# A change to a kernel

A Trainium2 kernel in raw Bass. Each change is traced through the code before it is run; then its result is given, and at the end why.

## The inputs

From the reference program:

~~~python
kernel_name = 'mk_gnn_preln_d4_gnn_r32_72e0b2'
~~~

The reference program's inputs, by name, type and shape:

~~~text
x: float32 [3125, 128]
src: int32 [53125]
dst: int32 [53125]
edge_attr_64: float32 [53125, 64]
edge_type_20: int32 [53125]
edge_weight: float32 [53125]
L0_gnn_W1: float32 [192, 128]
L0_gnn_b1: float32 [128]
L0_gnn_W2: float32 [128, 128]
L0_gnn_b2: float32 [128]
L0_gnn_U1: float32 [256, 128]
L0_gnn_c1: float32 [128]
L0_gnn_U2: float32 [128, 128]
L0_gnn_c2: float32 [128]
L1_gnn_W: float32 [128, 128]
L1_gnn_b: float32 [128]
L1_gnn_bn_gamma: float32 [128]
L1_gnn_bn_beta: float32 [128]
L1_gnn_ln_gamma: float32 [128]
L1_gnn_ln_beta: float32 [128]
L2_gnn_relation_embed: float32 [20, 128]
L3_gnn_qkv_w: float32 [384, 128]
L3_gnn_qkv_b: float32 [384]
L3_gnn_out_w: float32 [128, 128]
L3_gnn_out_b: float32 [128]
~~~

## The kernel

This version passes the check below. Parts that the changes do not touch are left out, as marked.

~~~python
from contextlib import ExitStack, contextmanager
import concourse.bass as bass
from concourse import mybir
F32 = mybir.dt.float32
BF16 = mybir.dt.bfloat16
I32 = mybir.dt.int32
ALU = mybir.AluOpType
ACT = mybir.ActivationFunctionType
AX = mybir.AxisListType
P = 128
BIG = 1.0e30
PART = 2
PARTS = 10
# ... lines 14 to 16 left out
ROW = 68
def program(nc, x_in, src, dst, attr, etype, eweight, W1, b1, W2, b2, U1, c1, U2, c2, gW, gb, bn_g, bn_b,
            ln_g, ln_b, rel, qkv_w, qkv_b, out_w, out_b, out):
    N, D = x_in.shape
    E, A = attr.shape
    NREL = rel.shape[0]
    WN = 125
    NW = N // WN
    EJ = E // WN
    HEADS = 8
    HD = D // HEADS
    PER_TURN = PART * PARTS
    T = -(-((E + NW * (P - 1)) // P) // PER_TURN) * PER_TURN
    TURNS = T // PER_TURN
# ... lines 31 to 37 stand in the diff
    by_window = lambda ap: ap.rearrange("(w p) d -> p w d", p=WN)
    by_lane = lambda ap: ap.rearrange("(l t) c -> l t c", l=P)
    outer = ExitStack()
    def keep(name, shape, dt=F32):
        return outer.enter_context(nc.sbuf_tensor(name, shape, dt))
    @contextmanager
    def stage(title):
# ... lines 45 to 47 left out
            def sb(name, shape, dt=F32):
                return ctx.enter_context(nc.sbuf_tensor(f"{title}_{name}", shape, dt))
# ... lines 50 to 52 left out
    def pipeline(eng, steps):
        furthest = max(ahead for ahead, _ in steps)
        peeled = -(-furthest // PARTS)
        def straight(parts):
            for at in parts:
                for ahead, f in steps:
                    if 0 <= at + ahead < NQ:
                        f((at + ahead) // PARTS, (at + ahead) % PARTS)
        straight(range(-furthest, 0))
        with eng.Fori(0, TURNS - peeled) as g:
            for p in range(PARTS):
                for ahead, f in steps:
                    f(g + (p + ahead) // PARTS, (p + ahead) % PARTS)
        straight(range((TURNS - peeled) * PARTS, NQ))
# ... lines 67 to 84 left out
    with outer:
        PS = outer.enter_context(nc.psum_tensor("PS", [P, 8 * 512], F32))
        def bank(b, parts, cols, at=0):
            return PS[0:parts, b * 512 + at:b * 512 + at + cols]
# ... lines 89 to 91 left out
        H = keep("H", [WN, NW, D])
# ... lines 93 to 102 left out
        iota = keep("iota", [P, P])
        iota1 = keep("iota1", [P, P])
        dmeta = keep("dmeta", [P, T + PER_TURN, 4])
        smeta = keep("smeta", [P, T + PER_TURN, 4])
# ... lines 107 to 126 left out
        with stage("places") as (sb, sem):
            raw = sb("raw", [P, 4, D])
            relraw = sb("relraw", [96, D])
            relpart = sb("relpart", [96, 2, D])
            keys = sb("keys", [WN, 3, EJ], I32)
            wts = sb("wts", [WN, EJ])
            ZT = 8
            zeros = sb("zeros", [P, ZT * ROW])
            lower = sb("lower", [P, P])
            wcol = sb("wcol", [WN, NW])
# ... lines 137 to 143 stand in the diff
            place = sb("place", [WN, 2, EJ], I32)
            small = sb("small", [WN, 10, NW])
            smalli = sb("smalli", [WN, 2, NW], I32)
# ... lines 147 to 160 stand in the diff
            counted, summed = sem("counted"), sem("summed")
            wins, wins_out, wins_in = sem("wins"), sem("wins_out"), sem("wins_in")
            dve_link, placed = sem("dve_link"), sem("placed")
# ... lines 164 to 170 stand in the diff
                    sp.wait_ge(zero_ready, 1)
                    for i, a in enumerate((dst, src, etype)):
                        sp.dma_start(keys[:, i, :], a.rearrange("(p j) -> p j", p=WN)).then_inc(loaded, 16)
                    sp.dma_start(wts[:, :], eweight.rearrange("(p j) -> p j", p=WN)).then_inc(loaded, 16)
# ... lines 175 to 182 stand in the diff
                             (rows1[:, 0, :], b2.unsqueeze(0)), (rows1[:, 1, :], c2.unsqueeze(0)),
                             (rows1[:, 2, :], b1.unsqueeze(0)), (qkvb[:, :], qkv_b.unsqueeze(0)),
                             (c1col[:, :], c1.unsqueeze(1)),
                             (raw[:, 0:3, :], qkv_w.rearrange("(i p) d -> p i d", p=P))]
                    plain += [(relraw[32 * i:32 * i + NREL, :], rel) for i in range(3)]
                    plain += [(vecs[:, i, :], a.partition_broadcast(WN)) for i, a in enumerate((gb, bn_g, bn_b, ln_g, ln_b, out_b))]
                    for o, a in plain:
                        sp.dma_start(o, a).then_inc(weights_in, 16)
                    sp.wait_ge(wins, 2)
                    for i in range(2):
                        sp.dma_start(win_tab[i].rearrange("(p q) -> p q", q=4), wvali[:, i, :]).then_inc(wins_out, 16)
                    sp.wait_ge(wins_out, 32)
                    for i, o in enumerate((off_d, off_s)):
                        sp.dma_start(o[:, :], win_tab[i:i + 1, :]).then_inc(wins_in, 16)
                    sp.wait_ge(wins_in, 32)
                    at = attr.rearrange("(p j) a -> p j a", p=WN)
# ... lines 199 to 213 stand in the diff
                    pool.memset(ones[:, :], 1.0).then_inc(const_made, 1)
                    for t in (iota, iota1):
                        pool.iota(t[:, :], [[1, P]], base=0 if t is iota else 1, channel_multiplier=0,
                                  allow_small_or_imprecise_dtypes=True).then_inc(const_made, 1)
                    pool.iota(wcol[:, :], [[1, NW]], base=0, channel_multiplier=0,
                              allow_small_or_imprecise_dtypes=True).then_inc(const_made, 1)
                    pool.iota(tcol[:, :], [[1, 4]], base=0, channel_multiplier=4,
# ... lines 221 to 232 stand in the diff
                            pool.sem_inc(staged_seen, 1)
# ... lines 234 to 244 stand in the diff
                def _(act):
                    act.wait_ge(turned, 1)
                    act.copy(qkvT[:, :], bank(0, P, 3 * D)).then_inc(turned_out, 1)
                    act.copy(outT[:, :], bank(1, P, D)).then_inc(turned_out, 1)
                    act.wait_ge(placed, 1)
# ... lines 250 to 260 stand in the diff
                @block.tensor
                def _(pe):
                    pe.wait_ge(consts, 2)
                    pe.wait_ge(weights_in, 16 * 24)
                    for i in range(3):
                        nc.tensor.transpose(bank(0, P, D, i * D), raw[:, i, :], ident[:, :])
                    nc.tensor.transpose(bank(1, P, D), raw[:, 3, :], ident[:, :]).then_inc(turned, 1)
                    for k in range(2):
                        pe.wait_ge(counted, k + 1)
# ... lines 270 to 292 stand in the diff
                        for op, bound, sign in ((ALU.is_lt, 0.0, -1.0), (ALU.is_ge, float(WN), 1.0)):
# ... lines 294 to 300 stand in the diff
                        link(v.tensor_tensor_scan(cum[:, :], flat, flat, 0.0, ALU.add, ALU.max))
                        ends, count, tiles, tcum, off = (small[:, i, :] for i in range(5))
                        link(v.tensor_copy(ends, cumw[:, :, EJ - 1]))
                        link(v.tensor_copy(count[:, 0:1], ends[:, 0:1]))
                        v.tensor_tensor(count[:, 1:NW], ends[:, 1:NW], ends[:, 0:NW - 1], ALU.subtract).then_inc(counted, 1)
                        dve.wait_ge(summed, k + 1)
                        total = bank(4 + k, WN, NW)
                        link(v.tensor_scalar(smalli[:, 0, :], total, float(P - 1), None, ALU.add))
                        link(v.tensor_scalar(smalli[:, 1, :], smalli[:, 0, :], 7, None, ALU.arith_shift_right))
                        link(v.tensor_copy(tiles, smalli[:, 1, :]))
                        link(v.tensor_tensor_scan(tcum, tiles, tiles, 0.0, ALU.add, ALU.max))
                        link(v.tensor_tensor(off, tcum, tiles, ALU.subtract))
                        link(v.tensor_scalar(off, off, float(P), -1.0, ALU.mult, ALU.add))
                        link(v.tensor_tensor(off, off, bank(2 + k, WN, NW), ALU.add))
                        link(v.tensor_tensor(off, off, ends, ALU.subtract))
                        link(v.tensor_tensor(off, off, count, ALU.add))
                        link(v.tensor_tensor(cumw, cumw, off.unsqueeze(2).broadcast_to([WN, NW, EJ]), ALU.add))
                        link(v.tensor_tensor(cumw, cumw, onehot[:, :, :], ALU.mult))
                        link(v.tensor_reduce(acc_place, cumw.rearrange("p w j -> p j w"), AX.X, ALU.add))
                        link(v.tensor_copy(ki[:, :], acc_place))
# ... lines 321 to 328 stand in the diff
                        v.tensor_scalar(wvali[:, k, :], wval[:, :], float(NW - 1), float(PITCH), ALU.min,
# ... lines 330 to 335 stand in the diff
                    v.tensor_scalar(ident128[:, :], ident[:, :], float(P), None, ALU.mult)
                    v.tensor_scalar(lane_diag[:, :], ident[:, :], lane[:, 0:1], None, ALU.mult)
# ... lines 338 to 343 stand in the diff
        qm3w = [QM3[:, i, :].rearrange("p (w c) -> p w c", c=PITCH) for i in range(3)]
        scores = keep("scores", [P, T, HEADS])
        def over_windows(col):
            return col.unsqueeze(2).broadcast_to([WN, NW, D])
        def over_nodes(row):
            return row.unsqueeze(1).broadcast_to([WN, NW, D])
        mean, var, std, rstd = (stat[:, i, :] for i in range(4, 8))
        def normalise(dve, link, squared, rooted, n, src_, eps=1e-5):
            v = nc.vector
            link(v.tensor_reduce(mean, src_, AX.X, ALU.add))
            link(v.tensor_scalar(mean, mean, 1.0 / D, None, ALU.mult))
            link(v.tensor_tensor(aux[:, :, :], src_, over_windows(mean), ALU.subtract))
            link(v.tensor_tensor(H[:, :, :], aux[:, :, :], aux[:, :, :], ALU.mult))
            link(v.tensor_reduce(var, H[:, :, :], AX.X, ALU.add))
            v.tensor_scalar(var, var, 1.0 / D, eps, ALU.mult, ALU.add).then_inc(squared, 1)
# ... lines 359 to 368 left out
        def product(title, source, weight, bias, width, prepare, prepare_root, finish, store, at_end=None):
            with stage(title) as (sb, sem):
# ... lines 371 to 374 left out
                picked, turned, turned_out = sem("picked"), sem("turned"), sem("turned_out")
                mixed, finished, stored = sem("mixed"), sem("finished"), sem("stored")
                stride = 256 if width <= 256 else 512
                with nc.Block() as block:
                    @block.vector
                    def _(dve):
                        link = Chain(dve, link_sem)
                        prepare(dve, link, squared, rooted)
                        dve.sem_inc(ready, 1)
                        dve.sem_inc(finished, 1)
# ... lines 385 to 391 left out
                    def _(act):
                        prepare_root(act, squared, rooted)
                        act.wait_ge(ready, 1)
                        with act.Fori(0, NW // BATCH) as g:
                            act.wait_ge(turned, g + 1)
                            act.copy(st[:, :, :], source[:, bass.ds(g * BATCH, BATCH), :]).then_inc(picked, 1)
                            act.wait_ge(turned, g + 2)
                            act.wait_ge(mixed, g + 1)
                            act.copy(hT[:, :, :], banks(0, 256, BATCH, D, WN)).then_inc(turned_out, 1)
                    @block.tensor
                    def _(pe):
                        pe.sem_inc(turned, 1)
                        pe.sem_inc(mixed, 1)
                        with pe.Fori(0, NW // BATCH) as g:
                            pe.wait_ge(picked, g + 1)
                            for i in range(BATCH):
                                last = nc.tensor.transpose(bank(0, D, WN, i * 256), st[:, i, :], ident[0:WN, 0:WN])
# ... lines 409 to 411 left out
                            for i in range(BATCH):
                                o = bank(3, WN, width, i * stride)
                                last = nc.tensor.matmul(o, hT[:, i, :], weight, start=True, stop=bias is None)
                                if bias is not None:
                                    last = nc.tensor.matmul(o, ones[0:1, 0:WN], bias, start=False, stop=True)
# ... lines 417 to 426 left out
        def edge_pass(kind, table, meta, off, name):
            with stage(name) as (sb, sem):
# ... lines 429 to 432 left out
                S = sb("S", [P, PARTS, PART, WN])
# ... lines 434 to 438 left out
                s_ready, turned, turned_out, mixed, used = (sem("s_ready"), sem("turned"), sem("turned_out"),
# ... lines 440 to 444 left out
                    rows = sb("rows", [P, PARTS, PART, ROW])
# ... lines 446 to 459 left out
                WIDTH = {"mlp": D + 2, "gcn": D, "rel": D + 1, "attend": D + HEADS}.get(kind)
# ... lines 461 to 472 left out
                with nc.Block() as block:
                    @block.gpsimd
                    def _(pool):
                        def gather(g, p):
                            pool.wait_ge(idx_ready, part(g, p) + 1)
                            pool.sem_inc(idx_seen, 1)
                            for k in range(PART):
                                pool.indirect_dma_start(
                                    out=gbuf[:, p, k, :], out_offset=None, in_=table,
                                    in_offset=bass.IndirectOffsetOnAxis(ap=slot[:, p, k:k + 1], axis=0)
# ... lines 483 to 485 left out
                    def _(sp):
                        if kind == "mlp":
                            def fetch(g, p):
                                sp.wait_ge(turned, part(g, p) + 1)
                                sp.wait_ge(meta_ready, part(g, p) + 1)
                                sp.dma_start(rows[:, p, :, :], by_src[:, tile(g, p), :]).then_inc(rows_in[p], 16)
                            pipeline(sp, [(0, fetch)])
                    @block.scalar
                    def _(act):
                        if kind != "gcn":
                            act.sem_inc(turned_out, 2)
                        act.sem_inc(made, MSGS)
                        if kind == "mlp":
                            act.sem_inc(meta_ready, PARTS)
                        if kind != "mlp":
                            act.wait_ge(index_made, 1)
                        def pick(g, p):
                            act.wait_ge(rows_free, part(g, p) + 1)
                            if kind == "mlp":
                                act.wait_ge(rows_in[p], g * 16 + 16)
                                act.copy(slot[:, p, :], rows[:, p, :, A]).then_inc(idx_ready, 1)
                            else:
                                act.copy(slot[:, p, :], index[:, tile(g, p)]).then_inc(idx_ready, 1)
                        def pick_meta(g, p):
# ... lines 510 to 513 left out
                            act.copy(mslot[:, p, :, :], m).then_inc(meta_ready, 1)
                        def evacuate(g, p):
# ... lines 516 to 519 left out
                            act.copy(lt[0:parts, p % 2, :, :], turned_at(p, parts) if kind == "mlp" else turned_b(p, parts)).then_inc(turned_out, 1)
                        def relu(g, p):
# ... lines 522 to 525 left out
                            act.copy(hm[:, p % MSGS, :, D], mslot[:, p, :, 2]).then_inc(made, 1)
                        def exponent(g, p):
# ... lines 528 to 530 left out
                            nc.scalar.activation(hm[:, p % MSGS, :, D:D + HEADS], dsc[:, p % MSGS, :, :], ACT.Exp,
                                                 scale=float(HD) ** -0.5).then_inc(made, 1)
                        def save_sorted(g, p):
                            act.wait_ge(mixed, part(g, p) + 3)
                            act.copy(tmeta[:, tile(g, p), :], mixed_at(p, P, 2)).then_inc(used, 1)
                        if kind == "mlp":
                            pipeline(act, [(8, pick), (6, pick_meta), (4, evacuate), (2, relu)])
                        elif kind == "gcn":
                            act.sem_inc(used, PARTS)
                            pipeline(act, [(8, pick), (6, pick_meta), (2, save_sorted)])
# ... lines 541 to 547 stand in the diff
                        if kind == "mlp":
                            pe.sem_inc(turned, PARTS)
                        if kind != "score":
                            pe.sem_inc(released, PARTS)
                        if kind == "rel":
                            pe.wait_ge(cleared, 1)
                        def turn(g, p):
                            q = part(g, p)
                            pe.wait_ge(turned_out, q + 1)
                            if kind == "mlp":
                                pe.wait_ge(rows_in[p], g * 16 + 16)
                                pe.sem_inc(pe_seen, 1)
                            else:
                                pe.wait_ge(s_ready, q + 1)
                            for k in range(PART):
                                if kind == "mlp":
                                    last = nc.tensor.transpose(turned_at(p, A)[:, k, :], rows[:, p, k, 0:A], ident[:, :])
                                elif kind == "rel":
                                    last = nc.tensor.transpose(turned_b(p, 96)[:, k, :], toh[:, p, k, :], ident_b[:, :])
                                else:
                                    last = nc.tensor.transpose(turned_b(p, WN)[:, k, :], Sb[:, p, k, :], ident_b[:, :])
                            last.then_inc(turned, 1)
                        def spread_keys(g, p):
                            pe.wait_ge(turned_out, part(g, p) + 1)
                            pe.wait_ge(meta_ready, part(g, p) + 1)
                            for k in range(PART):
                                o = turned_at(p, P)[:, k, :]
                                nc.tensor.matmul(o, lanes[:, p, k:k + 1].broadcast_to([P, P]), ident128[:, :], start=True, stop=False)
                                last = nc.tensor.matmul(o, ones_b[:, :], lane_diag[:, :], start=False, stop=True)
                            last.then_inc(turned, 1)
                        regs = [pe.alloc_register(f"{name}_pe_window{i}") for i in range(MSGS * PART)]
                        def mix(g, p):
# ... lines 580 to 583 left out
                            pe.wait_ge(turned_out, q + 3)
                            pe.wait_ge(used, q + PARTS - 1)
                            for k in range(PART):
                                lhs = lt[:, p % 2, k, :]
                                if kind == "mlp":
                                    last = nc.tensor.matmul(mixed_at(p, P, D)[:, k, :], lhs[0:A, :], W1b[:, :], start=True, stop=True)
                                elif kind == "rel":
                                    last = nc.tensor.matmul(mixed_at(p, P, D)[:, k, :], lhs[0:96, :], relS[:, :], start=True, stop=True)
                                elif kind == "gcn":
                                    last = nc.tensor.matmul(mixed_at(p, P, 2)[:, k, :], lhs, mslot[:, p, k, 0:2], start=True, stop=True)
                                else:
                                    cols, skip = (D, 0) if kind == "score" else (HEADS, D)
                                    for i in range(3):
                                        last = nc.tensor.matmul(mixed_at(p, P, cols)[:, k, :], lhs[0:WN, :],
                                                                QM3[:, i, bass.ds(at[k] + skip, cols)], start=(i == 0), stop=(i == 2))
                            last.then_inc(mixed, 1)
                        def total(g, p):
# ... lines 601 to 607 left out
                            elif kind == "rel":
                                pe.wait_ge(used, q + PARTS + 1)
                            else:
                                pe.wait_ge(msg_ready, q + PARTS + 1)
                            for k in range(PART):
                                rhs = gbuf[:, p, k, :] if kind == "gcn" else hm[:, p % MSGS, k, 0:WIDTH]
                                last = nc.tensor.matmul(summed_at(p, WIDTH)[:, k, :], S[:, p, k, :], rhs, start=True, stop=True)
# ... lines 615 to 621 stand in the diff
                        if kind != "mlp":
                            v.tensor_copy(index[:, :], meta[:, :, 0]).then_inc(index_made, 1)
                        v.memset(hm[:, :, :, :], 1.0).then_inc(cleared, 1)
                        v.memset(acc[:, :, :], 0.0).then_inc(cleared, 1)
                        dve.wait_ge(cleared, 2)
                        dve.sem_inc(added, 4)
                        if kind != "gcn":
                            dve.sem_inc(used, PARTS)
                        if kind == "gcn":
                            dve.sem_inc(turned_out, 2)
                        if kind == "score":
                            dve.sem_inc(released, PARTS)
                        if kind == "attend":
                            dve.sem_inc(msg_ready, PARTS)
                        def one_hot(g, p):
# ... lines 637 to 641 left out
                            if kind == "gcn":
                                for k in range(PART):
                                    last = v.tensor_scalar(S[:, p, k, :], iota1[:, 0:WN], mslot[:, p, k, 1:2],
                                                           mslot[:, p, k, 2:3], ALU.is_equal, ALU.mult)
                            else:
                                last = v.tensor_tensor((Sb if kind == "score" else S)[:, p, :, :], iota1[:, 0:WN].unsqueeze(1).broadcast_to([P, PART, WN]),
                                                       dl(p).unsqueeze(2).broadcast_to([P, PART, WN]), ALU.is_equal)
                            if kind == "attend":
                                last = v.tensor_tensor(Sb[:, p, :, :], iota1[:, 0:WN].unsqueeze(1).broadcast_to([P, PART, WN]),
                                                       dl(p).unsqueeze(2).broadcast_to([P, PART, WN]), ALU.is_equal)
                            if kind == "rel":
                                last = v.tensor_tensor(toh[:, p, :, :].rearrange("e k (c r) -> e k c r", c=3),
                                                       iota[:, 0:32].unsqueeze(1).unsqueeze(1).broadcast_to([P, PART, 3, 32]),
                                                       mslot[:, p, :, 1:2].unsqueeze(2).broadcast_to([P, PART, 3, 32]), ALU.is_equal)
                            last.then_inc(s_ready, 1)
                        def sort_tile(g, p):
                            q = part(g, p)
                            dve.wait_ge(turned, q + 1)
                            for k in range(PART):
                                last = v.tensor_scalar(below[:, p, k, :], turned_at(p, P)[:, k, :], mslot[:, p, k, 3:4], 0.0,
                                                       ALU.is_lt, ALU.add, accum_out=rank[:, p % 2, k:k + 1])
                            last.then_inc(rank_written, 1)
                            dve.wait_ge(rank_written, q + 1)
                            dve.wait_ge(mixed, q + 1)
                            v.tensor_tensor(lt[:, p % 2, :, :], iota[:, :].unsqueeze(1).broadcast_to([P, PART, P]),
                                            rank[:, p % 2, :].unsqueeze(2).broadcast_to([P, PART, P]),
                                            ALU.is_equal).then_inc(turned_out, 1)
# ... lines 669 to 674 left out
                        def times_relation(g, p):
# ... lines 676 to 679 left out
                            v.tensor_tensor(hm[:, p % MSGS, :, 0:D], mixed_at(p, P, D), gbuf[:, p, :, :], ALU.mult).then_inc(used, 1)
                        def score(g, p):
# ... lines 682 to 684 left out
                            v.tensor_tensor(tmp[:, p % MSGS, :, :], mixed_at(p, P, D), gbuf[:, p, :, :], ALU.mult).then_inc(used, 1)
                            dve.wait_ge(used, q + PARTS + 1)
                            dve.sem_inc(product_done, 1)
# ... lines 688 to 690 left out
                        def shift(g, p):
# ... lines 692 to 694 left out
                            v.tensor_tensor(dsc[:, p % MSGS, :, :], scores[:, tile(g, p), :], mixed_at(p, P, HEADS),
                                            ALU.subtract).then_inc(used, 1)
                        def weigh(g, p):
# ... lines 698 to 700 left out
                            for k in range(PART):
                                last = v.tensor_tensor(
                                    hm[:, p % MSGS, k, 0:D].rearrange("e (h d) -> e h d", h=HEADS),
                                    gbuf[:, p, k, :].rearrange("e (h d) -> e h d", h=HEADS),
                                    hm[:, p % MSGS, k, D:D + HEADS].unsqueeze(2).broadcast_to([P, HEADS, HD]), ALU.mult)
                            last.then_inc(msg_ready, 1)
                        regs = [dve.alloc_register(f"{name}_dve_window{i}") for i in range(MSGS * PART)]
                        at = []
                        def add_up(g, p):
                            q = part(g, p)
                            if p % MSGS == 0:
                                dve.load(regs, off[0:1, bass.ds(g * PER_TURN + p * PART, MSGS * PART)])
                                at[:] = [dve.snap(r, min_val=0, max_val=(NW - 1) * PITCH) for r in regs]
                            dve.wait_ge(released, q + PARTS + 1)
                            for k in range(PART):
                                dve.wait_ge(added, q * 2 + (k + 3))
                                a = acc[:, k, bass.ds(at[p % MSGS * PART + k], WIDTH)]
                                v.tensor_tensor(a, summed_at(p, WIDTH)[:, k, :], a, ALU.add).then_inc(added, 1)
                        pipeline(dve, {"mlp": [(5, one_hot), (2, add_gathered), (0, add_up)],
# ... lines 720 to 726 stand in the diff
            G = MAXG
            R = G * HEADS
            assert ROUNDS * SLOTS * G == T
            with stage("max") as (sb, sem):
                dsel = sb("dsel", [P, SLOTS, 2, G, HEADS])
                dlT = sb("dlT", [R, SLOTS, P])
                first = sb("first", [R, SLOTS, P + 1])
                reset = sb("reset", [R, SLOTS, P])
                best = sb("best", [R, SLOTS, P])
                mrhs = sb("mrhs", [P, SLOTS, G, HEADS + 1])
                S8 = sb("S8", [P, SLOTS, G, WN])
                gap = sb("gap", [WN, SLOTS, G])
                cand = sb("cand", [WN, SLOTS, G, HEADS])
# ... lines 740 to 742 left out
                                                             sem("link"))
# ... lines 744 to 760 left out
                with nc.Block() as block:
                    @block.scalar
                    def _(act):
                        def pick(g, p):
# ... lines 765 to 767 left out
                            act.copy(dsel[:, p, 1, :, :], tmeta[:, t, 1].unsqueeze(2).broadcast_to([P, G, HEADS])).then_inc(picked, 1)
                        def lanes(g, p):
                            act.wait_ge(turned, turn_of(g, p) + 1)
                            act.copy(dlT[:, p, :], turned_at(p, P)).then_inc(dl_out, 1)
                        def unturn(g, p):
                            act.wait_ge(back, turn_of(g, p) + 1)
                            act.copy(mrhs[:, p, :, 0:HEADS], bank(3, P, R).rearrange("e (t h) -> e t h", t=G)).then_inc(back_out, 1)
                        act.wait_ge(cleared, 4)
                        act.sem_inc(back_out, 1)
                        rounds(act, [(3, pick), (2, lanes), (1, unturn)])
                    @block.tensor
                    def _(pe):
                        def turn(g, p):
                            pe.wait_ge(scanned, turn_of(g, p) + 1)
                            pe.sem_inc(pe_seen, 1)
                            pe.wait_ge(picked, turn_of(g, p) + 1)
                            pe.sem_inc(pe_seen, 1)
# ... lines 785 to 793 left out
                        def spread_out(g, p):
# ... lines 795 to 797 left out
                            for i in range(G):
                                last = nc.tensor.matmul(spread_at(p)[:, i * (HEADS + 1):(i + 1) * (HEADS + 1)], S8[:, p, i, :],
# ... lines 800 to 935 left out
            link_sem, squared, rooted, summed = sem("link"), sem("squared"), sem("rooted"), sem("summed")
# ... lines 937 to 993 left out
                link_sem, squared, rooted, stored, done = sem("link"), sem("squared"), sem("rooted"), sem("stored"), sem("done")
# ... lines 995 to 1080 left out
~~~

## The check

Each version is built for the chip and then run in the instruction-level simulator with its race detector on. The run must end, and the outputs must be finite and agree with the reference within bounds. A version can fail by a data race, a semaphore race, a deadlock, NaN or inf, wrong values, a read of memory that it has not written, or a refusal by the build. The simulator fills memory that was never written with NaN and refuses most reads of bytes that still belong to an earlier tile.

## Change 1, to the kernel above

~~~diff
--- before.py
+++ after.py
@@ -31,7 +31,6 @@
     NQ = T // PART
     assert N == NW * WN and E == EJ * WN and D == 128 and A == 64 and NW % 5 == 0
     dst_rows = nc.dram_tensor("dst_rows", (P * T, ROW), F32, kind="Internal").ap()
-    src_rows = nc.dram_tensor("src_rows", (P * T, 4), F32, kind="Internal").ap()
     win_tab = nc.dram_tensor("win_tab", (2, T), I32, kind="Internal").ap()
     tables = [nc.dram_tensor(f"table{i}", (N, D), F32, kind="Internal").ap() for i in range(7)]
     tab_p, tab_h, tab_x0, tab_x1, tab_x2, tab_k, tab_v = tables
@@ -137,7 +136,8 @@
             TQ = T // 4
             tcol = sb("tcol", [TQ, 4])
             onehot = sb("onehot", [WN, NW, EJ], BF16)
-            cum = sb("cum", [WN, NW * EJ])
+            cum_all = sb("cum", [P, NW * EJ])
+            cum = cum_all[0:WN, :]
             cumw = cum[:, :].rearrange("p (w j) -> p w j", j=EJ)
             kf = H[:, :, :].rearrange("p w d -> p (w d)")[:, 0:5 * EJ].rearrange("p (i j) -> p i j", i=5)
             ki = sb("ki", [WN, EJ], I32)
@@ -147,14 +147,22 @@
             wcmp = sb("wcmp", [TQ, 4, NW])
             wval = sb("wval", [TQ, 4])
             wvali = sb("wvali", [TQ, 2, 4], I32)
-            meta = sb("meta", [WN, EJ, 8])
+            meta = sb("meta", [WN, EJ, 9])
             RING = 17
             HALF = [(0, 9), (9, 8)]
             CHUNKS = EJ // RING
             assert CHUNKS * RING == EJ and TQ <= P
             rowbuf = sb("rowbuf", [WN, RING, ROW])
-            smallbuf = sb("smallbuf", [WN, RING, 4])
-            placebuf = sb("placebuf", [WN, 2, RING], I32)
+            smallbuf = sb("smallbuf", [WN, RING, 5])
+            placebuf = sb("placebuf", [WN, RING], I32)
+            tiles_b = sb("tiles_b", [WN, T], BF16)
+            zeros_b = sb("zeros_b", [WN, T], BF16)
+            SLOTS = HALF[0][1]
+            LAG = HALF[1][1]
+            CODE = T + 3 * P
+            assert T <= 512 and SLOTS * CODE <= NW * EJ and NREL <= 32 and N <= 4096
+            spots = onehot[:, :, :].rearrange("p w j -> p (w j)")[:, 0:SLOTS * CODE].rearrange("p (s c) -> p s c", c=CODE)
+            CODE_BANK = (6, 7, 0)
             loaded, zero_ready, zeroed = sem("loaded"), sem("zero_ready"), sem("zeroed")
             const_made, consts = sem("const_made"), sem("consts")
             weights_in, turned, turned_out = sem("weights_in"), sem("turned"), sem("turned_out")
@@ -164,7 +172,7 @@
             attr_in = [sem(f"attr_in{h}") for h in range(2)]
             scattered = [sem(f"scattered{h}") for h in range(2)]
             staged, staged_seen = sem("staged"), sem("staged_seen")
-            smeta_in = sem("smeta_in")
+            spotted, spots_used, decoded_in = sem("spotted"), sem("spots_used"), sem("decoded_in")
             with nc.Block() as block:
                 @block.sync
                 def _(sp):
@@ -175,8 +183,6 @@
                     sp.wait_ge(zero_ready, 1)
                     z = zeros[:, :].unsqueeze(1).broadcast_to([P, T // ZT, ZT * ROW])
                     sp.dma_start(dst_rows.rearrange("(l g t) c -> l g (t c)", l=P, t=ZT), z).then_inc(zeroed, 16)
-                    z = zeros[:, 0:ZT * 4].unsqueeze(1).broadcast_to([P, T // ZT, ZT * 4])
-                    sp.dma_start(src_rows.rearrange("(l g t) c -> l g (t c)", l=P, t=ZT), z).then_inc(zeroed, 16)
                     plain = [(X[:, :, :], by_window(x_in)), (W1a[:, :], W1[0:D, :]), (W1b[:, :], W1[D:D + A, :]),
                              (W2s[:, :], W2), (U1a[:, :], U1[0:D, :]), (U1b[:, :], U1[D:2 * D, :]), (U2s[:, :], U2),
                              (gWs[:, :], gW), (raw[:, 3, :], out_w),
@@ -199,15 +205,13 @@
                     def load(c):
                         for h, (lo, n) in enumerate(HALF):
                             if not isinstance(c, int):
-                                sp.wait_ge(scattered[h], c * (32 * n))
+                                sp.wait_ge(scattered[h], c * (16 * n))
                             sp.dma_start(rowbuf[:, lo:lo + n, 0:A], at[:, bass.ds(c * RING + lo, n), :]).then_inc(attr_in[h], 16)
                     load(0)
                     with sp.Fori(1, CHUNKS) as c:
                         load(c)
                     for h, (lo, n) in enumerate(HALF):
-                        sp.wait_ge(scattered[h], 32 * n * CHUNKS)
-                    sp.dma_start(smeta[:, 0:T, :], by_lane(src_rows)).then_inc(smeta_in, 16)
-                    sp.wait_ge(smeta_in, 16)
+                        sp.wait_ge(scattered[h], 16 * n * CHUNKS)
                     sp.wait_ge(weights_in, 16 * len(plain))
                 @block.gpsimd
                 def _(pool):
@@ -221,12 +225,14 @@
                               allow_small_or_imprecise_dtypes=True).then_inc(const_made, 1)
                     pool.iota(lane[:, :], [[0, 1]], base=0, channel_multiplier=1,
                               allow_small_or_imprecise_dtypes=True).then_inc(const_made, 1)
-                    pool.wait_ge(const_made, 6)
+                    pool.iota(tiles_b[:, :], [[1, T]], base=-(T // 2), channel_multiplier=0,
+                              allow_small_or_imprecise_dtypes=True).then_inc(const_made, 1)
+                    pool.wait_ge(const_made, 7)
                     pool.affine_select(out=ident[:, :], in_=ones[:, :], compare_op=ALU.is_equal, fill=0.0, base=0,
                                        pattern=[[-1, P]], channel_multiplier=1).then_inc(consts, 1)
                     pool.affine_select(out=lower[:, :], in_=ones[:, :], compare_op=ALU.is_gt, fill=0.0, base=0,
                                        pattern=[[1, P]], channel_multiplier=-1).then_inc(consts, 1)
-                    pool.wait_ge(zeroed, 32)
+                    pool.wait_ge(zeroed, 16)
                     def send(c):
                         for h, (lo, n) in enumerate(HALF):
                             pool.wait_ge(staged, c * 2 + (h + 1))
@@ -234,11 +240,10 @@
                             pool.wait_ge(attr_in[h], c * 16 + 16)
                             pool.sem_inc(staged_seen, 1)
                             for j in range(lo, lo + n):
-                                for i, (rows, buf) in enumerate(((dst_rows, rowbuf), (src_rows, smallbuf))):
-                                    pool.indirect_dma_start(
-                                        out=rows, in_=buf[:, j, :], in_offset=None,
-                                        out_offset=bass.IndirectOffsetOnAxis(ap=placebuf[:, i, j:j + 1], axis=0)
-                                    ).then_inc(scattered[h], 16)
+                                pool.indirect_dma_start(
+                                    out=dst_rows, in_=rowbuf[:, j, :], in_offset=None,
+                                    out_offset=bass.IndirectOffsetOnAxis(ap=placebuf[:, j:j + 1], axis=0)
+                                ).then_inc(scattered[h], 16)
                     with pool.Fori(0, CHUNKS) as c:
                         send(c)
                 @block.scalar
@@ -250,11 +255,12 @@
                     def put(c):
                         for h, (lo, n) in enumerate(HALF):
                             if not isinstance(c, int):
-                                act.wait_ge(scattered[h], c * (32 * n))
+                                act.wait_ge(scattered[h], c * (16 * n))
+                                act.wait_ge(spotted, c * RING + (lo + n - RING))
                             j = bass.ds(c * RING + lo, n)
                             act.copy(rowbuf[:, lo:lo + n, A:ROW], meta[:, j, 0:4])
-                            act.copy(smallbuf[:, lo:lo + n, :], meta[:, j, 4:8])
-                            act.copy(placebuf[:, :, lo:lo + n], place[:, :, j]).then_inc(staged, 1)
+                            act.copy(smallbuf[:, lo:lo + n, :], meta[:, j, 4:9])
+                            act.copy(placebuf[:, lo:lo + n], place[:, 0, j]).then_inc(staged, 1)
                     put(0)
                     with act.Fori(1, CHUNKS) as c:
                         put(c)
@@ -270,23 +276,39 @@
                         nc.tensor.matmul(bank(2 + k, WN, NW), lower[0:WN, 0:WN], small[:, 1, :], start=True, stop=True)
                         nc.tensor.matmul(bank(4 + k, P, NW), ones[0:WN, :], small[:, 1, :], start=True,
                                          stop=True).then_inc(summed, 1)
+                    pe.wait_ge(turned_out, 2)
+                    pe.wait_ge(placed, 1)
+                    for i in range(3):
+                        nc.tensor.matmul(bank(CODE_BANK[i], P, T), zeros_b[:, 0:P], zeros_b[:, :], start=True, stop=False)
+                    with pe.Fori(0, CHUNKS) as c:
+                        for s in range(RING):
+                            pe.wait_ge(spotted, c * RING + (s + 1))
+                            spot = spots[:, s % SLOTS, :]
+                            for i in range(3):
+                                last = nc.tensor.matmul(bank(CODE_BANK[i], P, T), spot[:, T + i * P:T + (i + 1) * P],
+                                                        spot[:, 0:T], start=False, stop=False)
+                            last.then_inc(spots_used, 1)
+                    for i in range(3):
+                        last = nc.tensor.matmul(bank(CODE_BANK[i], P, T), zeros_b[:, 0:P], zeros_b[:, :], start=False, stop=True)
+                    last.then_inc(decoded_in, 1)
                 @block.vector
                 def _(dve):
                     link = Chain(dve, dve_link)
                     v = nc.vector
                     v.memset(relraw[:, :], 0.0)
+                    v.memset(zeros_b[:, :], 0.0)
                     v.memset(zeros[:, :], 0.0).then_inc(zero_ready, 1)
                     link(v.memset(meta[:, :, :], 0.0))
                     for m in (dmeta, smeta, tmeta):
                         link(v.memset(m[:, T:T + PER_TURN, :], 0.0))
-                    dve.wait_ge(const_made, 6)
+                    dve.wait_ge(const_made, 7)
                     dve.wait_ge(loaded, 64)
                     link(v.tensor_copy(meta[:, :, 2], wts[:, :]))
-                    link(v.tensor_copy(meta[:, :, 5], keys[:, 2, :]))
                     kv, hi, lo, fix, acc_place = (kf[:, i, :] for i in range(5))
                     for k in range(2):
                         link(v.tensor_copy(kv, keys[:, k, :]))
-                        link(v.tensor_copy(meta[:, :, 4 if k == 0 else 0], kv))
+                        if k == 1:
+                            link(v.tensor_copy(meta[:, :, 0], kv))
                         link(v.tensor_scalar(ki[:, :], kv, 1.0 / WN, None, ALU.mult))
                         link(v.tensor_copy(hi, ki[:, :]))
                         link(v.scalar_tensor_tensor(out=lo, in0=hi, scalar=-float(WN), in1=kv, op0=ALU.mult, op1=ALU.add))
@@ -294,7 +316,18 @@
                             link(v.tensor_scalar(fix, lo, bound, sign, op, ALU.mult))
                             link(v.tensor_tensor(hi, hi, fix, ALU.add))
                             link(v.scalar_tensor_tensor(out=lo, in0=fix, scalar=-float(WN), in1=lo, op0=ALU.mult, op1=ALU.add))
-                        link(v.tensor_scalar(meta[:, :, 1 if k == 0 else 6], lo, 1.0, None, ALU.add))
+                        if k == 0:
+                            link(v.tensor_scalar(meta[:, :, 1], lo, 1.0, None, ALU.add))
+                        else:
+                            link(v.tensor_scalar(fix, lo, 1.0, 32.0, ALU.add, ALU.mult))
+                            link(v.tensor_copy(lo, keys[:, 2, :]))
+                            link(v.tensor_tensor(fix, fix, lo, ALU.add))
+                            link(v.tensor_copy(lo, keys[:, 0, :]))
+                            link(v.scalar_tensor_tensor(out=fix, in0=fix, scalar=4096.0, in1=lo, op0=ALU.mult, op1=ALU.add))
+                            link(v.tensor_copy(place[:, 1, :], fix))
+                            for i, (shift, mask) in enumerate(((16, 255), (8, 255), (0, 255))):
+                                link(v.tensor_scalar(ki[:, :], place[:, 1, :], shift, mask, ALU.arith_shift_right, ALU.bitwise_and))
+                                link(v.tensor_copy(meta[:, :, 6 + i], ki[:, :]))
                         link(v.tensor_tensor(onehot[:, :, :], hi.unsqueeze(1).broadcast_to([WN, NW, EJ]),
                                              wcol[:, :].unsqueeze(2).broadcast_to([WN, NW, EJ]), ALU.is_equal))
                         flat = onehot[:, :, :].rearrange("p w j -> p (w j)")
@@ -321,8 +354,12 @@
                         link(v.tensor_scalar(place[:, k, :], ki[:, :], 7, None, ALU.arith_shift_right))
                         link(v.tensor_copy(fix, place[:, k, :]))
                         link(v.scalar_tensor_tensor(out=lo, in0=fix, scalar=-float(P), in1=acc_place, op0=ALU.mult, op1=ALU.add))
-                        link(v.scalar_tensor_tensor(out=place[:, k, :], in0=lo, scalar=float(T), in1=fix, op0=ALU.mult,
-                                                    op1=ALU.add))
+                        if k == 0:
+                            link(v.scalar_tensor_tensor(out=place[:, 0, :], in0=lo, scalar=float(T), in1=fix, op0=ALU.mult,
+                                                        op1=ALU.add))
+                        else:
+                            link(v.tensor_copy(meta[:, :, 5], lo))
+                            link(v.tensor_scalar(meta[:, :, 4], fix, float(T // 2), None, ALU.subtract))
                         link(v.tensor_tensor(wcmp[:, :, :], tcum[0:TQ, :].unsqueeze(1).broadcast_to([TQ, 4, NW]),
                                              tcol[:, :].unsqueeze(2).broadcast_to([TQ, 4, NW]), ALU.is_le))
                         link(v.tensor_reduce(wval[:, :], wcmp[:, :, :], AX.X, ALU.add))
@@ -330,6 +367,18 @@
                                         ALU.mult).then_inc(wins, 1)
                     dve.wait_ge(wins, 2)
                     dve.sem_inc(placed, 1)
+                    dve.sem_inc(spots_used, LAG)
+                    with dve.Fori(0, CHUNKS) as c:
+                        for h, (lo_, n) in enumerate(HALF):
+                            dve.wait_ge(staged, c * 2 + (h + 1))
+                            for s in range(lo_, lo_ + n):
+                                dve.wait_ge(spots_used, c * RING + (s + 1))
+                                spot = spots[:, s % SLOTS, :]
+                                v.tensor_scalar(spot[:, 0:T], tiles_b[:, :], smallbuf[:, s, 0:1], None, ALU.is_equal)
+                                for i in range(3):
+                                    last = v.tensor_scalar(spot[:, T + i * P:T + (i + 1) * P], iota[0:WN, :], smallbuf[:, s, 1:2],
+                                                           smallbuf[:, s, 2 + i:3 + i], ALU.is_equal, ALU.mult)
+                                last.then_inc(spotted, 1)
                     dve.wait_ge(consts, 2)
                     v.tensor_copy(ones_b[:, :], ones[:, :])
                     v.tensor_copy(ident_b[:, :], ident[:, :])
@@ -338,6 +387,17 @@
                     dve.wait_ge(weights_in, 16 * 24)
                     hi_, rest = relpart[:, 0, :], relpart[:, 1, :]
                     split_parts(link, relraw[:, :], relS, hi_, rest)
+                    code, codei = cum_all[:, 0:T], cum_all[:, T:2 * T].bitcast(I32)
+                    parti = cum_all[:, 2 * T:3 * T].bitcast(I32)
+                    dve.wait_ge(decoded_in, 1)
+                    link(v.tensor_copy(code, bank(CODE_BANK[2], P, T)))
+                    for i, unit in ((1, 256.0), (0, 65536.0)):
+                        link(v.scalar_tensor_tensor(out=code, in0=bank(CODE_BANK[i], P, T), scalar=unit, in1=code,
+                                                    op0=ALU.mult, op1=ALU.add))
+                    link(v.tensor_copy(codei, code))
+                    for i, shift, mask in ((0, 0, 4095), (1, 12, 31), (2, 17, 127)):
+                        link(v.tensor_scalar(parti, codei, shift, mask, ALU.arith_shift_right, ALU.bitwise_and))
+                        link(v.tensor_copy(smeta[:, 0:T, i], parti))
         QM = keep("QM", [WN, NW * PITCH])
         qmw = QM[:, :].rearrange("p (w c) -> p w c", c=PITCH)
         QM3 = keep("QM3", [WN, 3, NW * PITCH], BF16)
@@ -541,7 +601,7 @@
                         elif kind in ("rel", "score"):
                             pipeline(act, [(8, pick), (6, pick_meta), (4, evacuate)])
                         else:
-                            pipeline(act, [(8, pick), (6, pick_meta), (5, evacuate), (3, exponent)])
+                            pipeline(act, [(8, pick), (8, pick_meta), (5, evacuate), (3, exponent)])
                     @block.tensor
                     def _(pe):
                         pe.sem_inc(mixed, 2)
@@ -615,7 +675,7 @@
                             last.then_inc(released, 1)
                         pipeline(pe, {"mlp": [(4, turn), (3, mix), (1, total)], "rel": [(4, turn), (3, mix), (1, total)],
                                       "gcn": [(4, spread_keys), (2, mix), (1, total)], "score": [(4, turn), (3, mix)],
-                                      "attend": [(5, turn), (4, mix), (1, total)]}[kind])
+                                      "attend": [(6, turn), (4, mix), (1, total)]}[kind])
                     @block.vector
                     def _(dve):
                         v = nc.vector
@@ -720,7 +780,7 @@
                                        "gcn": [(5, one_hot), (3, sort_tile), (0, add_up)],
                                        "rel": [(5, one_hot), (2, times_relation), (0, add_up)],
                                        "score": [(5, one_hot), (2, score)],
-                                       "attend": [(5, one_hot), (4, shift), (2, weigh), (0, add_up)]}[kind])
+                                       "attend": [(7, one_hot), (3, shift), (2, weigh), (0, add_up)]}[kind])
         def greatest_scores():
             SLOTS = 5
             ROUNDS = T // MAXG // SLOTS
~~~

### Trace

1. Inventory, in diff order.
 - `src_rows` (DRAM) is removed.
 - `cum` becomes a view of `cum_all` on 128 partitions.
 - `meta` grows to 9 columns, `smallbuf` to 5, `placebuf` loses an axis. `tiles_b`, `zeros_b` and `spots` (over `onehot`) are new, as is `CODE_BANK = (6, 7, 0)`.
 - `smeta_in` gives way to `spotted, spots_used, decoded_in`.
 - SP loses one zero DMA and the `smeta` load; scatter counts go from 32 to 16 per edge.
 - Pool gains one iota (7 counts), waits `zeroed` 16, and sends one indirect DMA per column.
 - ACT's `put` gains a wait on `spotted`.
 - PE gains an accumulating loop, and DVE gains the packing, the spot loop and the decode.
 - In attend, `pick_meta` goes 6→8, `turn` 5→6, `one_hot` 5→7 and `shift` 4→3.

2. Counts after removal. `dst_rows` is the only zero DMA left, so `zeroed` reaches 16. First half: 9 DMAs × 16 = 144 per chunk, and both SP and ACT wait `c * (16 * n)`. Second half: 128 per chunk. Pool makes ones, two iotas, wcol, tcol, lane and tiles_b: seven increments, awaited as 7 by Pool and DVE. These close.

3. Packing. Is the code exact in fp32? The largest is (125·32+31)·4096+4095 = 16515071, below 2^24 = 16777216. The bytes are at most 255, exact in bf16. `tiles_b` runs from -T/2 to T/2-1, at most 256 in magnitude because `T <= 512`, also exact. Does clobbering `lo` hurt? `hi` feeds `onehot` untouched, and `lo` is rewritten from `acc_place` before its next read. `place[:, 1, :]` serves as scratch and is overwritten later by the shift. The shift and mask ops take int32 in and out, which fits the raw-bit mode the Trainium skill describes on its page about DVE scalar operands.

4. Placement. The old row was `lo*T+fix`, that is lane·T+tile, and `by_lane` put it at [lane, tile]. The new matmul has the lane code as stationary [125,128] and the tile one-hot as moving [125,T], giving [128,T] with each slot hit by one edge. Values agree, and unfilled slots are 0 as before.

5. Spot ring. Slots are `s % 9`: s = 0..8 use 0..8, s = 9..16 use 0..7. Edge n waits `spots_used >= n+1` with a credit of 8, so PE has finished edges up to n-8. At c=0, s=9 (n=9), slot 0 was used by edge 0: PE has finished 0 and 1. At c=1, s=0 (n=17), slot 0 was used by edge 9: finished up to 9. Slot 8 comes back after 17 edges. The tightest distance is 8, just covered. PE waits `spotted >= n+1` and increments on the last of its three matmuls. The last edge behaves the same.

6. Can the two increments of `spots_used` meet a wait in either order? DVE's `sem_inc(spots_used, LAG)` precedes its first `spotted`, and PE's first increment waits for that `spotted`. The increments are ordered, so no ambiguity.

7. `smallbuf` reuse. ACT's first half waits `spotted >= 17c-8`, which is 17(c-1)+9: the first nine columns read. The second half waits 17c. `rowbuf` and `placebuf` remain under `scattered`. DVE waits `staged` 2c+h+1, incremented on ACT's third copy. No cycle: ACT needs the previous chunk from DVE and Pool, DVE needs PE up to n-8, and PE needs only DVE's spot n.

8. PSUM. Bank 0 held the QKV transposes; PE waits `turned_out` 2, so ACT has read them. Banks 2 to 5 belong to the count sums. The first matmul per bank has `start=True` over all T columns of 128 partitions, later ones accumulate, and one group is open per bank. The PSUM page of the Trainium skill makes interleaved groups in different banks independent. DVE reads after `decoded_in`, on the last matmul. `zeros_b` is set by DVE long before `placed`, which PE awaits.

9. Storage overlays. `onehot` is last read by linked DVE ops before `wins`, so spots may overwrite it; the assert bounds `SLOTS * CODE`. `code`, `codei` and `parti` lie in `cum_all`, whose last reader is also linked DVE work; each is written on all 128 partitions before being read.

10. Decode. Low byte, then ×256, then ×65536; masks 4095, 31 and 127 give dst, relation and lo+1, the former columns 0, 1, 2. Column 3 of `smeta[:, 0:T]` used to arrive as zero by the DMA. Now only the tail `T:T+PER_TURN` has it. Is column 3 read? `index` takes column 0, and rel uses `mslot[:, p, :, 1:2]`; in the printed lines column 3 of `mslot` is indexed only in gcn's `sort_tile`. The copy `act.copy(mslot[:, p, :, :], m)` may carry it, but `m` and the width of `mslot` are left out. `tmeta` has 2 columns, as `save_sorted` shows, so the width may depend on the pass. This stays open and no fault can be shown from it.

11. Attend, with leads. At DVE step i, `shift` takes i+3, and `mix(i+3)` is PE step i-1. `mix(i+4)` waits `used >= q+9`, meaning shift i+2, DVE step i-1. `exponent(i+3)` follows shift at the same step; `weigh(i+2)` needs an exponent from ACT step i-1. `turn(i+6)` needs one-hot i+6 (DVE step i-1) and evacuate i+4 (ACT step i-1). `one_hot(i+7)` needs metadata from ACT step i-1. S is kept from lead 7 to lead 1, inside 10 slots. The longest lead stays 8, so the peel is unchanged. Some waits are left out, but the printed ones make no cycle.

12. Space: `meta` adds 4·EJ bytes and the two bf16 strips 4·T; the total cannot be formed. Pointer scalars are both fp32, so they share a dtype, as required.

13. Weighing. The ring reuse at distance 8 is the riskiest new access, and `dve.sem_inc(spots_used, LAG)` with the `s + 1` wait closes it. The main remaining risk is an unwritten `smeta` column 3 being copied in the rel pass, a never-written read if it occurs. Printed lines do not establish it, so a pass is the likelier forecast.

Verdict before the run: it passes the check (chance of passing: 62 in 100).

### Result

The version read memory that it had not written, or went out of bounds.

~~~text
RuntimeError: Attempt to read data for sbuf tensor smeta (id: 20) accessed memory that's partially uninitialized
~~~

## Trying a fix

Steps 10 and 13 found it: `smeta` (id: 20) is partially uninitialized because decode fills columns 0 to 2 of `smeta[:, 0:T]`, and the removed DMA supplied column 3. A repair can write that zero column; doing so beside the tail memset covers every later reader.

~~~diff
--- before.py
+++ after.py
@@ -302,4 +302,5 @@
                     for m in (dmeta, smeta, tmeta):
                         link(v.memset(m[:, T:T + PER_TURN, :], 0.0))
+                    link(v.memset(smeta[:, 0:T, 3], 0.0))
                     dve.wait_ge(const_made, 7)
                     dve.wait_ge(loaded, 64)
~~~

With the memset, all four columns of `smeta[:, 0:T]` are written before the stage ends: three by decode, the fourth as the zero it held before. The memset is linked DVE work, touches no byte of the decode, takes no space and alters no count awaited elsewhere. The remaining risk is a second fault in the new leads of the attend pass, whose waits are partly left out. The printed waits close, so a pass is likely. Chance of passing: 82 in 100.

The patched version passed the check.

The pass confirms that the unwritten bytes were column 3 of `smeta[:, 0:T]`, and no second fault showed; the patched version was not run on a chip. The patch cures the fault by writing those bytes. It keeps the whole change and costs one more linked DVE write. The same zeros could be written beside the decode. Whether a narrower copy into `mslot` would do cannot be told, since `m` is left out. The run names no reader of the column, and if no arithmetic reads it from `smeta`, the patch changes no output on a chip: it only makes the copied bytes defined.

## Why change 1 failed

The rule comes from the check: a read of memory that the version has not written can fail, whether or not any arithmetic uses the value. Before the change, one full-width load from a zeroed and scattered `src_rows` protected these rows. The reader is likely `act.copy(mslot[:, p, :, :], m)`, which rests on left-out lines. On a chip (not run) that copy would likely carry stale bytes harmlessly, since the printed use of column 3 of `mslot` is gcn's `sort_tile`. The gcn pass likely does not take its metadata from `smeta`: its `one_hot` multiplies by column 2, where `smeta` holds lo+1 and not the edge weight. The calls of `edge_pass` are left out, so this is inferred.

The trace in hindsight. Step 10 went wrong in its weighing, not in its facts. It let the fault go because the width of `mslot` "may depend on the pass", and the two-column `tmeta` was the only ground for that.

The printed code pointed the other way: `act.copy(mslot[:, p, :, :], m)` takes all columns of `mslot`, `sort_tile` indexes `mslot[:, p, k, 3:4]`, and `smeta` is declared four wide. A buffer that loses its only full-width writer and keeps a full-row copy nearby made the failure more likely than not. Step 13 then named this risk and still forecast a pass, ranking the ring reuse above it.

The ring, packing and attend counts in steps 3, 5, 7 and 11 hold, and the patched version passed with those lines unchanged.

To carry over. When a load that fills a whole buffer is replaced by column-by-column writes, compare the columns written with the declared width, and count a full-row copy as a read of every column even if no later arithmetic uses one of them.
